# A change to a kernel

A Trainium2 kernel in raw Bass for eight cores. Each change is traced through the code before it is run; then its result is given, and at the end why.

## The inputs

From the reference program:

~~~python
kernel_name = 'mk_sandwich_d1_jaxref_4096_9d2f96'
def setup_inputs(seed: int = 0):
    np.random.seed(seed)
    _w = jnp.asarray
    def _L0_attn_setup():
        import jax, jax.numpy as jnp
        import numpy as np
        B, S, HID = (1, 2048, 4096)
        H, HK, D = (32, 8, 128)
        L = D // 4
        key = jax.random.key(seed)
        ks = jax.random.split(key, 7)
        s = 0.02
        return {'hidden_states': jax.random.normal(ks[0], (B, S, HID), jnp.float32), 'Wq': jax.random.normal(ks[1], (H * D, HID), jnp.float32) * s, 'Wk_down': jax.random.normal(ks[2], (HK * L, HID), jnp.float32) * s, 'Wv_down': jax.random.normal(ks[3], (HK * L, HID), jnp.float32) * s, 'Wk_up': jax.random.normal(ks[4], (HK * D, HK * L), jnp.float32) * s, 'Wv_up': jax.random.normal(ks[5], (HK * D, HK * L), jnp.float32) * s, 'Wo': jax.random.normal(ks[6], (HID, H * D), jnp.float32) * s}
    _L0_attn_in = _L0_attn_setup()
    def _L0_ffn_setup():
        import jax, jax.numpy as jnp
        import numpy as np
        N_EXPERTS = 28
        TOP_K = 2
        RANK = 8
        LORA_ALPHA = 16
        SCALING = LORA_ALPHA / RANK
        TEMP = 1.0
        key = jax.random.key(seed)
        ks = jax.random.split(key, 5)
        B, S, D_IN, D_OUT = (4, 2048, 4096, 4096)
        x = jax.random.normal(ks[0], (B, S, D_IN), dtype=jnp.float32)
        base_W = jax.random.normal(ks[1], (D_OUT, D_IN), dtype=jnp.float32) * (1.0 / np.sqrt(D_IN))
        gate_W = jax.random.normal(ks[2], (N_EXPERTS, D_IN), dtype=jnp.float32) * (1.0 / np.sqrt(D_IN))
        lora_A = jax.random.normal(ks[3], (N_EXPERTS, RANK, D_IN), dtype=jnp.float32) * (1.0 / np.sqrt(D_IN))
        lora_B = jax.random.normal(ks[4], (N_EXPERTS, D_OUT, RANK), dtype=jnp.float32) * 0.01
        return {'x': x, 'base_W': base_W, 'gate_W': gate_W, 'lora_A': lora_A, 'lora_B': lora_B}
    _L0_ffn_in = _L0_ffn_setup()
    _d = {
        "L0_attn_hidden_states": _L0_attn_in["hidden_states"],
        "L0_attn_Wq": _L0_attn_in["Wq"],
        "L0_attn_Wk_down": _L0_attn_in["Wk_down"],
        "L0_attn_Wv_down": _L0_attn_in["Wv_down"],
        "L0_attn_Wk_up": _L0_attn_in["Wk_up"],
        "L0_attn_Wv_up": _L0_attn_in["Wv_up"],
        "L0_attn_Wo": _L0_attn_in["Wo"],
        "L0_ffn_base_W": _L0_ffn_in["base_W"],
        "L0_ffn_gate_W": _L0_ffn_in["gate_W"],
        "L0_ffn_lora_A": _L0_ffn_in["lora_A"],
        "L0_ffn_lora_B": _L0_ffn_in["lora_B"],
    }
    _x0 = _d["L0_attn_hidden_states"]
    _d["L0_attn_hidden_states"] = jax.random.normal(jax.random.fold_in(jax.random.key(seed), 1), (2, 4096, 4096), dtype=_x0.dtype)
    del _x0
    return _d
~~~

## The kernel

This version passes the check below. Parts that the changes do not touch are left out, as marked.

~~~python
import math
import numpy as np
import concourse.bass as bass
import concourse.mybir as mybir
from concourse.bass_utils import run_bass_kernel_spmd
F32 = mybir.dt.float32
BF16 = mybir.dt.bfloat16
I32 = mybir.dt.int32
AF = mybir.ActivationFunctionType
AL = mybir.AluOpType
AX = mybir.AxisListType.X
SEQ = 4096
DM = 4096
EPS = 1e-5
SCALE = 1.0 / math.sqrt(128.0)
GSCALE = 2.0
NE = 28
KB = 1024
O_A = 16512
O_B = O_A + 64 * KB
O_C = O_B + 64 * KB
O_D = O_C + 32 * KB
O_E = O_D + 32 * KB
O_ONES, O_ID, O_B32, O_QRT, O_TRI, O_THR = O_E, O_E + 256, O_E + 512, O_E + 768, O_E + 832, O_E + 896
O_NCS = O_E + 928
O_SM = O_NCS + 160
O_BST = O_SM + 512
O_WS = O_BST + 384
O_R = O_WS + 1536
class T:
    pass
def tensors(nc):
    t = T()
    ein = lambda name, shape: nc.dram_tensor(name, shape, F32, kind="ExternalInput").ap()
# ... lines 35 to 46 left out
    t.OUT = nc.dram_tensor("OUT", [1024, DM], F32, kind="ExternalOutput").ap()
    t.RMD = nc.dram_tensor("RMD", [6, 2, 512], F32, kind="Internal").ap()
    internal = lambda name, shape, dt: nc.dram_tensor(name, shape, dt, kind="Internal").ap()
# ... lines 50 to 54 left out
    A = lambda name, shape, dt, off: nc.alloc_sbuf_tensor_at(name, shape, dt, offset=off)
# ... lines 56 to 107 left out
    t.PS = [nc.alloc_psum_tensor("ps%d" % i, [128, 1024], F32) for i in range(4)]
    S = nc.alloc_semaphore
# ... lines 110 to 120 left out
    t.ws_rdy = S("ws_rdy")
    t.qm_mm, t.cs_mm = S("qm_mm"), S("cs_mm")
    t.q_ev = S("q_ev")
    t.xt_mm, t.xc_rdy = S("xt_mm"), S("xc_rdy")
    t.ncs_rd = S("ncs_rd")
    t.tile_st = S("tile_st")
# ... lines 127 to 165 left out
def bank(t, b):
    return t.PS[b // 2][:, (b % 2) * 512:(b % 2 + 1) * 512]
def bank16(t, b):
    return bank(t, b).bitcast(BF16)
class Piece:
    def __init__(self, kt, q0, off, strip):
        self.kt, self.q0, self.n, self.off, self.strip = kt, q0, 512 - q0, off, strip
def half_units(half):
    units = []
    if half == 1:
        for i in range(8):
            units.append([Piece(2 * i, 0, 0, False), Piece(2 * i + 1, 0, 512, False)])
    k0 = 16 * half
    banks = [[0]] + [[i, 16 - i] for i in range(1, 8)]
    for b in range(0, 8, 2):
        unit = []
        for j in range(2):
            off = j * 512
            for k in banks[b + j]:
                unit.append(Piece(k0 + k, 32 * k, off, True))
                off += 512 - 32 * k
        units.append(unit)
    units.append([Piece(k0 + 8, 256, 0, True)])
    return units
UNITS = half_units(0) + half_units(1)
NU = len(UNITS)
NU0 = 5
ZB = {7: (0, 4), 14: (5, 12), 17: (13, 17)}
NZ = len(ZB)
NSLOT = 3
NPR = 16
LAG = 5
MASKED = [any(p.strip for p in u) for u in UNITS]
NMASK = sum(MASKED)
def zbatch(n):
    h, u = divmod(n, NU)
    return h * NZ + sum(u > hi for lo, hi in ZB.values())
def masks_to(n):
    h, u = divmod(n, NU)
    return h * NMASK + sum(MASKED[:u + 1])
def z_plan(half):
    load, out, first = [0] * 4, [], [True] * 4
    units = UNITS[:NU0] if half == 0 else UNITS[NU0:]
    for unit in units:
        mine = []
        for p in unit:
            if half == 0 and p.kt == 0:
                for g in range(4):
                    mine.append([p, g, True, False])
                first = [False] * 4
                continue
            g = min(range(4), key=lambda x: (load[x], x))
            mine.append([p, g, first[g], False])
            load[g] += p.n
            first[g] = False
        out.append(mine)
    seen = [False] * 4
    for mine in reversed(out):
        for m in reversed(mine):
            if not seen[m[1]]:
                m[3] = seen[m[1]] = True
    return out
ZPLAN = z_plan(0) + z_plan(1)
def entries():
    out = []
    pre = [("V", 0, i) for i in range(8)]
    for g in range(8):
        items = []
        if g < 7:
            items += [("K", g + 1, i) for i in range(4)]
            p = g // 2 + 1
            if p < 4:
                items += [("V", p, (g % 2) * 4 + i) for i in range(4)]
        for uu in range(4 * NU):
            h, u = g * 4 + uu // NU, uu % NU
            out.append(("S", h, u))
            if h == 0 and u < 6:
                out += [pre.pop(0) for _ in range(2 if u < 2 else 1)]
            if u in (4, 8) and items and h > 0:
                out.append(items.pop(0))
        if g == 0:
            out += items
    return out
ENT = entries()
INDEX = {e: i for i, e in enumerate(ENT)}
S_NO = {}
for _e in ENT:
    if _e[0] == "S":
        S_NO[_e] = len(S_NO)
LATE = 3
def spreads():
    out = {}
    for h in range(32):
        out[INDEX["S", h, 7] + 2] = 2 * h
        out[INDEX["S", h, 17] + 2] = 2 * h + 1
    return out
SPREAD = spreads()
def half_steps():
    out = {}
    def put(j, *what):
        out.setdefault(j, []).append(what)
    for h in range(32):
        put(INDEX["S", h, 4] + LATE, "o", h, 0)
        put(INDEX["S", h, 7] + LATE, "z", h, 0)
        put(INDEX["S", h, 17] + LATE, "o", h, 1)
        put(INDEX["S", h, 17] + LATE, "z", h, 1)
        for half, u in ((0, 7), (1, 17)):
            e = INDEX["S", h, u] + 2 + LATE
            put(e, "r", h, half, 0)
            put(e + 1, "r", h, half, 1)
            put(e + 2, "s", h, half)
    return out
STEPS = half_steps()
def pass_of(stage, half, oc):
    return stage * 16 + half * 8 + oc
TRANS = {pass_of(st, 1 - st, 1 + k): (4 * st + k) for st in range(2) for k in range(4)}
LORA = {pass_of(0, 1, 5): 0, pass_of(1, 0, 5): 1}
def weight_stream():
    out, freed, used = [], [], 0
    for p in range(32):
        stage, oc = p // 16, p % 8
        for q in range(4):
            out.append(("WO" if stage == 0 else "BW", oc * 4 + q))
            if stage == 0 and q == 3:
                freed.append(("y_mm", 4 * (p + 1)))
            else:
                used += 1
                freed.append(("w_mm", used))
            if p in LORA and q == 0:
                out += [("AG", 0), ("AG", 1)]
                used += 1
                freed += [("w_mm", used), ("h_mm", LORA[p] + 1)]
    return out, freed
STREAM, FREED = weight_stream()
FIRST = {}
for _n, _e in enumerate(STREAM):
    if _e[0] != "AG":
        FIRST[(len(FIRST) // 4, len(FIRST) % 4)] = _n
RAW = 5
SUMS = list(range(RAW)) + [32, 33, 34, 35]
SUM_NO = {k: n for n, k in enumerate(SUMS)}
def gpsimd_program(nc, t):
    g = nc.gpsimd
    g.iota(t.IOTI[:, 0:32], pattern=[[4, 32]], base=0, channel_multiplier=-1)
    g.iota(t.IOTI[:, 32:160], pattern=[[1, 128]], base=0, channel_multiplier=-1)
    g.drain()
    g.tensor_copy(t.IOTF[:], t.IOTI[:])
    g.drain().then_inc(t.iota_rdy, 1)
    for qt in range(4):
        for hd in range(2):
            g.dma_start(out=t.WQ[hd][:, qt * 1024:(qt + 1) * 1024],
                        in_=t.WQ4[hd][:, qt * 1024:(qt + 1) * 1024]).then_inc(t.wqq_ld[qt * 2 + hd], 16)
        for k in range(4):
            p = qt * 4 + k
            g.dma_start(out=t.XT[:, p * 2048:(p + 1) * 2048], in_=t.XTO[p]).then_inc(t.xt_ld[p], 16)
    def wq_released(hd):
        if hd < RAW:
            g.wait_ge(t.cw_mm, SUM_NO[hd] + 1)
        else:
            g.wait_ge(t.qm_mm, hd + 1)
    for hd in range(2, 32):
        if hd >= 3:
            wq_released(hd - 3)
        g.dma_start(out=t.WQ[hd % 3][:], in_=t.WQ4[hd]).then_inc(t.wq_ld[hd % 3], 16)
        if 6 <= hd < 30:
            n = hd - 6
            g.wait_ge(t.sq_mm, 32)
            if n >= 2:
                g.wait_ge(t.tile_st, n - 1)
            g.dma_start(out=t.XS[n % 2][:], in_=t.XB[n]).then_inc(t.xs_ld[n % 2], 16)
        if 25 <= hd < 28:
            g.dma_start(out=t.WKV[hd - 25][:], in_=t.WKVD4[hd - 25]).then_inc(t.wkv_ld[hd - 25], 16)
    wq_released(29)
    g.dma_start(out=t.WKV[3][:], in_=t.WKVD4[3]).then_inc(t.wkv_ld[3], 16)
    for n in range(24):
        if n < 7:
            g.wait_ge(t.xo_mm, n + 1)
        else:
            m = n - 7
            if m % 4 < 3:
                g.wait_ge(t.xr_mm, (m // 4) * 3 + m % 4 + 1)
            else:
                g.wait_ge(t.kv_mm, 8 + 4 * (m // 4 + 1))
        g.dma_start(out=t.XR[n % 7][:], in_=t.XTB[n]).then_inc(t.xr_ld[n % 7], 16)
        if n == 6:
            g.wait_ge(t.kv_mm, 8)
            g.dma_start(out=t.WUP[:], in_=t.WKUV[:]).then_inc(t.wup_ld, 16)
    for n in range(32):
        g.dma_start(out=t.WOC[n], in_=t.WO[n]).then_inc(t.woc_st[n // 4], 16)
    for tile in range(8):
        g.dma_start(out=t.XOC[tile], in_=t.XOWN[tile * 128:(tile + 1) * 128, :]).then_inc(t.xoc_st, 16)
    for k in range(2):
        g.dma_start(out=t.AGC[k], in_=t.AG[k]).then_inc(t.agc_st, 16)
    for oc in range(8):
        g.dma_start(out=t.BMC[oc], in_=t.BM[oc]).then_inc(t.bmc_st, 16)
    for n in range(32):
        g.dma_start(out=t.BWC[n], in_=t.BW[n]).then_inc(t.bwc_st[n // 4], 16)
    g.wait_ge(t.xoc_st, 128)
    g.wait_ge(t.z_mm, 32 * NZ)
    def residual(tile):
        if tile > 0:
            g.wait_ge(t.x1_rdy, tile)
        g.dma_start(out=t.XRA[:], in_=t.XOC[tile]).then_inc(t.xa_ld, 16)
    def reload(tile):
        if tile < 2:
            g.wait_ge(t.x1_rdy, 8)
        else:
            g.wait_ge(t.out_rdy, 2 * (tile - 1))
        g.wait_ge(t.x1_st[tile], 16)
        g.dma_start(out=t.X1R[tile % 2][:], in_=t.X1D[tile]).then_inc(t.x1_ld[tile % 2], 16)
    def store(tile):
        for hf in range(2):
            g.wait_ge(t.out_rdy, 2 * tile + hf + 1)
            g.dma_start(out=t.OUT[tile * 128:(tile + 1) * 128, hf * 2048:(hf + 1) * 2048],
                        in_=t.OSTA[hf][:]).then_inc(t.outa_st[hf], 16)
    residual(0)
    for tile in range(4):
        residual(tile + 1)
        g.wait_ge(t.x1_rdy, tile + 1)
        g.dma_start(out=t.X1D[tile], in_=t.Y[tile][:]).then_inc(t.x1_st[tile], 16)
    for tile in range(5, 8):
        residual(tile)
    reload(0)
    reload(1)
    for tile in range(4):
        store(tile)
        if tile < 2:
            reload(tile + 2)
    for hf in range(2):
        g.wait_ge(t.outa_st[hf], 64)
def tensor_program(nc, t):
    pe = nc.tensor
    def chunk_sums(k, b):
        w = t.WQ[k % 3] if k < 32 else t.WKV[k - 32]
        for m in range(8):
            grp = m % 4
            mm = pe.matmul(bank(t, b)[grp * 32:(grp + 1) * 32, :], t.ONES[:, 0:32],
                           w[:, m * 512:(m + 1) * 512], start=(m < 4), stop=(m >= 4))
        mm.then_inc(t.cw_mm, 1)
    def column_sum(k, out):
        n = SUM_NO[k]
        pe.wait_ge(t.ws_rdy, n + 1)
        ws = t.WSH[:, (n % 2) * 256:(n % 2 + 1) * 256]
        pe.matmul(out, ws[:, 0:128], t.B32[:, 0:1], start=True, stop=False)
        pe.matmul(out, ws[:, 128:256], t.B32[:, 0:1], start=False, stop=True).then_inc(t.cs_mm, 1)
    def squares(c):
        pe.wait_ge(t.sq_rdy, c + 1)
        for e in range(2):
            mm = pe.matmul(bank(t, 6 + e), t.ONES[:], t.SQ[c % 4][:, e * 512:(e + 1) * 512],
                           start=(c == 0), stop=(c == 31))
        mm.then_inc(t.sq_mm, 1)
    pe.wait_ge(t.const_rdy, 1)
    for c in range(32):
        if c % 8 == 0:
            pe.wait_ge(t.wqq_ld[c // 8 * 2], 16)
            pe.wait_ge(t.wqq_ld[c // 8 * 2 + 1], 16)
        if c % 2 == 0:
            pe.wait_ge(t.xt_ld[c // 2], 16)
        for hd in range(2):
            for e in range(2):
                mm = pe.matmul(bank(t, 2 * hd + e), t.WQ[hd][:, c * 128:(c + 1) * 128],
                               t.XT[:, c * 1024 + e * 512:c * 1024 + (e + 1) * 512],
                               start=(c == 0), stop=(c == 31))
            if c == 31:
                mm.then_inc(t.qm_mm, 1)
        for e in range(2):
            mm = pe.matmul(bank(t, 4 + e), t.ONES[:],
                           t.XT[:, c * 1024 + e * 512:c * 1024 + (e + 1) * 512],
                           start=(c == 0), stop=(c == 31))
        if c == 31:
            mm.then_inc(t.own_mm, 1)
        if c > 0:
            squares(c - 1)
    squares(31)
    def q_product(hd, c, e):
        b0 = (4, 0, 2)[(hd - 2) % 3]
        return pe.matmul(bank(t, b0 + e), t.WQ[hd % 3][:, c * 128:(c + 1) * 128],
                         t.XT[:, c * 1024 + e * 512:c * 1024 + (e + 1) * 512],
                         start=(c == 0), stop=(c == 31))
    def q_ready(hd):
        pe.wait_ge(t.wq_ld[hd % 3], 16 * (hd // 3 + (1 if hd % 3 == 2 else 0)))
    pe.wait_ge(t.mean_rd, 1)
    q_ready(2)
    for c in range(32):
        for e in range(2):
            mm = q_product(2, c, e)
        if c == 31:
            mm.then_inc(t.qm_mm, 1)
        if c == 7:
            pe.wait_ge(t.var_rd, 1)
            chunk_sums(0, 6)
            chunk_sums(1, 7)
        if c == 23:
            column_sum(0, bank(t, 6)[:, 0:1])
            column_sum(1, bank(t, 7)[:, 0:1])
    pe.wait_ge(t.q_ev, 1)
    chunk_sums(2, 6)
    pe.wait_ge(t.q_ev, 2)
    q_ready(3)
    q_ready(4)
    for c in range(32):
        for hd in (3, 4):
            for e in range(2):
                mm = q_product(hd, c, e)
            if c == 31:
                mm.then_inc(t.qm_mm, 1)
            elif hd == 4:
                mm.then_inc(t.xt_mm, 1)
        if c == 7:
            column_sum(2, bank(t, 6)[:, 0:1])
    chunk_sums(3, 7)
    pe.wait_ge(t.q_ev, 3)
    chunk_sums(4, 6)
    for hd in range(RAW, 32):
        pe.wait_ge(t.q_ev, hd - 2)
        q_ready(hd)
        for c in range(32):
            if hd == RAW:
                pe.wait_ge(t.xc_rdy, c + 1)
            for e in range(2):
                mm = q_product(hd, c, e)
            if c == 31:
                mm.then_inc(t.qm_mm, 1)
            if hd == RAW and c == 23:
                column_sum(3, bank(t, 7)[:, 0:1])
                column_sum(4, bank(t, 6)[:, 0:1])
            if hd >= 28 and c == 15:
                column_sum(hd + 4, bank(t, 6 + hd % 2)[:, 0:1])
        if 27 <= hd < 31:
            cg = hd - 27
            if cg >= 2:
                pe.wait_ge(t.ncs_rd, cg - 1)
            pe.wait_ge(t.wkv_ld[cg], 16)
            chunk_sums(32 + cg, 6 + cg % 2)
    def own_down(c, e, cg):
        mm = pe.matmul(bank(t, e * 4 + cg), t.WKV[cg][:, c * 128:(c + 1) * 128],
                       t.XT[:, c * 1024 + e * 512:c * 1024 + (e + 1) * 512],
                       start=(c == 0), stop=(c == 31))
        if c == 31:
            mm.then_inc(t.kv_mm, 1)
        return mm
    pe.wait_ge(t.q_ev, 31)
    for c in range(8):
        for e in range(2):
            for cg in range(2):
                own_down(c, e, cg)
    pe.wait_ge(t.q_ev, 33)
    pe.wait_ge(t.ncs_rd, 4)
    for c in range(8):
        for e in range(2):
            for cg in range(2, 4):
                mm = own_down(c, e, cg)
        if c % 4 == 3:
            mm.then_inc(t.xo_mm, 1)
    for c in range(8, 24):
        for e in range(2):
            for cg in range(4):
                mm = own_down(c, e, cg)
        if c % 4 == 3:
            mm.then_inc(t.xo_mm, 1)
    for e in range(2):
        for c in range(24, 32):
            for cg in range(4):
                mm = own_down(c, e, cg)
            if e == 1 and c == 27:
                mm.then_inc(t.xo_mm, 1)
    def k_item(a, b, ps):
        for j2 in range(2):
            for pair in range(2):
                kc = ((2 * b + j2) * 4 + pair) * 512
                mm = pe.matmul(ps[:, j2 * 512:(j2 + 1) * 512],
                               t.WUP[:, pair * 1024 + a * 128:pair * 1024 + (a + 1) * 128],
                               t.KCV[:, kc:kc + 512], start=(pair == 0), stop=(pair == 1))
        mm.then_inc(t.k_mm, 1)
    for i in range(6):
        for c in range(32):
            n = i * 4 + c // 8
            if c % 8 == 0:
                pe.wait_ge(t.xr_ld[n % 7], 16 * (n // 7 + 1))
            for cg in range(4):
                if c == 0:
                    pe.wait_ge(t.kv_ev, i * 4 + cg + 1)
                mm = pe.matmul(bank(t, (i % 2) * 4 + cg), t.WKV[cg][:, c * 128:(c + 1) * 128],
                               t.XR[n % 7][:, (c % 8) * 512:(c % 8 + 1) * 512],
                               start=(c == 0), stop=(c == 31))
                if c == 31:
                    mm.then_inc(t.kv_mm, 1)
            if c % 8 == 7 and c < 31:
                mm.then_inc(t.xr_mm, 1)
            if i == 5 and c in (15, 19, 23, 27):
                b = (c - 15) // 4
                if b == 0:
                    pe.wait_ge(t.wup_ld, 16)
                    pe.wait_ge(t.kv_ev, 28)
                if b >= 2:
                    pe.wait_ge(t.ka_ev, b - 1)
                k_item(0, b, t.PS[b % 2])
    def k_ready(a, n):
        pe.wait_ge(t.ka_ev, a * 4 + n)
    def v_ready(p, n):
        if p == 0:
            pe.wait_ge(t.va_ev, min(n, 4))
            if n > 4:
                pe.wait_ge(t.vd_ev, n - 4)
        else:
            pe.wait_ge(t.va_ev, 4 + (p - 1) * 8 + n)
    def slot_free(j):
        if j < 2:
            pe.wait_ge(t.ka_ev, 3 + j)
            return
        if j < 3:
            pe.wait_ge(t.kv_ev, 30)
            return
        kind, a, b = ENT[j - NSLOT]
        if kind == "S":
            pe.wait_ge(t.exp_rdy, S_NO[ENT[j - NSLOT]] + 1)
        elif kind == "K":
            k_ready(a, b + 1)
        else:
            v_ready(a, b + 1)
    def front(j):
        kind, a, b = ENT[j]
        ps = t.PS[j % NSLOT]
        slot_free(j)
        if kind == "S":
            gk = a // 4
            half = 0 if b < NU0 else 1
            k_ready(gk, max(p.kt for p in UNITS[b]) // 8 + 1)
            for p in UNITS[b]:
                q = (half * 32 + a) * 512
                mm = pe.matmul(ps[:, p.off:p.off + p.n], t.KF[gk % 2][:, p.kt * 128:(p.kt + 1) * 128],
                               t.Q[:, q + p.q0:q + 512], start=True, stop=True)
            mm.then_inc(t.s_mm, 1)
        elif kind == "K":
            k_item(a, b, ps)
        else:
            if a == 0:
                pe.wait_ge(t.kv_ev, 28 + b // 2 + 1)
            for tl in range(4):
                for pair in range(2):
                    kc = (b * 4 + 2 + pair) * 512 + tl * 128
                    mm = pe.matmul(ps[:, tl * 256:(tl + 1) * 256], t.KCV[:, kc:kc + 128],
                                   t.WUP[:, 2048 + pair * 1024 + a * 256:2048 + pair * 1024 + (a + 1) * 256],
                                   start=(pair == 0), stop=(pair == 1))
            mm.then_inc(t.v_mm, 1)
    def zsum(h, lo, hi):
        half = 0 if hi < NU0 else 1
        if lo in (0, NU0):
            if 2 * h + half > 0:
                pe.wait_ge(t.n_rd, 2 * h + half)
            else:
                pe.wait_ge(t.kv_ev, 32)
        for u in range(lo, hi + 1):
            buf = t.P[(h * NU + u) % NPR]
            for p, grp, first, last in ZPLAN[u]:
                st = t.QRT if (half == 0 and p.kt == 0) else t.ONES
                mm = pe.matmul(bank(t, 7)[grp * 32:(grp + 1) * 32, p.q0:512], st[:, 0:32],
                               buf[:, p.off:p.off + p.n], start=first, stop=last)
        mm.then_inc(t.z_mm, 1)
    def back(i):
        kind, h, u = ENT[i]
        if kind != "S":
            return
        n, gk, half = h * NU + u, h // 4, 0 if u < NU0 else 1
        if MASKED[u]:
            pe.wait_ge(t.msk_rdy, masks_to(n))
        else:
            pe.wait_ge(t.exp_rdy, n + 1)
        v_ready(gk // 2, max(p.kt for p in UNITS[u]) // 4 + 1)
        if u in (0, NU0):
            if 2 * h + half > 0:
                pe.wait_ge(t.o_cp, 2 * h + half)
            else:
                pe.wait_ge(t.kv_ev, 31)
        for k, p in enumerate(UNITS[u]):
            v0 = p.kt * 256 + (gk % 2) * 128
            mm = pe.matmul(bank(t, 6)[:, p.q0:512], t.VF[(gk // 2) % 2][:, v0:v0 + 128],
                           t.P[n % NPR][:, p.off:p.off + p.n],
                           start=(u in (0, NU0) and k == 0),
                           stop=(u in (NU0 - 1, NU - 1) and k == len(UNITS[u]) - 1))
        if u in (NU0 - 1, NU - 1):
            mm.then_inc(t.o_mm, 1)
        if u in ZB:
            zsum(h, *ZB[u])
    def spread(m):
        pe.wait_ge(t.z_cp, m + 1)
        pe.matmul(bank(t, 7), t.B32[:], t.ZS[m % 2][:], start=True, stop=True).then_inc(t.n_mm, 1)
# ... lines 653 to 660 left out
    def wload(n):
        pe.wait_ge(t.w_ld[n % 4], 16 * (n // 4 + 1))
    def transposes(tile, b0):
        pe.wait_ge(t.x1_rdy, tile + 1)
        for k in range(4):
            for c8 in range(8):
                c = k * 8 + c8
                tp = pe.transpose(bank16(t, b0 + k)[:, c8 * 128:(c8 + 1) * 128],
                                  t.Y[tile][:, c * 128:(c + 1) * 128], t.IDENT[:])
            tp.then_inc(t.tp_mm, 1)
    def lora_rows(half, n, b0):
        pe.wait_ge(t.tpa_ev, 8 * half + 8)
        pe.wait_ge(t.tpv_ev, 8 * half + 8)
        for k in range(2):
            wload(n + k)
            for tt in range(4):
                for c in range(16):
                    q = (half * 32 + k * 16 + c) * 512
                    mm = pe.matmul(bank(t, b0 + tt)[:, 0:252], t.Q[:, q + tt * 128:q + (tt + 1) * 128],
                                   t.W[(n + k) % 4][:, c * 252:(c + 1) * 252],
                                   start=(k == 0 and c == 0), stop=(k == 1 and c == 15))
            if k == 0:
                mm.then_inc(t.w_mm, 1)
        mm.then_inc(t.h_mm, 1)
    def gated_rows(half, b0):
        pe.wait_ge(t.hs_rdy, half * 4 + 4)
        for tt in range(4):
            pe.transpose(bank16(t, b0)[:, 512 + tt * 128:512 + (tt + 1) * 128],
                         t.HS[tt][:, 0:128], t.IDENT[:])
            tp = pe.transpose(bank16(t, b0 + 1)[0:96, 512 + tt * 128:512 + (tt + 1) * 128],
                              t.HS[tt][:, 128:224], t.IDENT[:])
        tp.then_inc(t.hst_mm, 1)
# ... lines 693 to 708 left out
    def others_evicted(p):
        if p <= 16:
            pe.wait_ge(t.y_ev, 4 * p)
        else:
            pe.wait_ge(t.f_ev, 4 * (p - 16))
    def product(p, c, tt):
        half = p // 8 % 2
        q = (half * 32 + c) * 512 + tt * 128
        return pe.matmul(bank(t, p % 2 * 4 + tt), t.Q[:, q:q + 128],
                         t.W[FIRST[p, c // 8] % 4][:, (c % 8) * 512:(c % 8 + 1) * 512],
                         start=(c == 0), stop=(c == 31 and p < 16))
    def lora_out(p, tt):
        half, b = p // 8 % 2, (p - 16) % 2
        if tt == 0:
            pe.wait_ge(t.bm_ld[b], 16 * ((p - 16) // 2 + 1))
        q = half * 512 + tt * 128
        pe.matmul(bank(t, p % 2 * 4 + tt), t.HST[:, q:q + 128], t.BMS[b][:, 0:512], start=False, stop=False)
        pe.matmul(bank(t, p % 2 * 4 + tt), t.HST[0:96, 1024 + q:1024 + q + 128], t.BMS[b][0:96, 512:1024],
                  start=False, stop=True).then_inc(t.f_mm, 1)
    for p in range(31):
        other = (1 - p % 2) * 4
        for c in range(32):
            if c % 8 == 0:
                wload(FIRST[p, c // 8])
            if p == 0 and (c == 0 or c >= 28):
                pe.wait_ge(t.on_rdy, 2 * max(c, 27) + 1)
            if p == 0 and c == 4:
                spread(63)
            for tt in range(4):
                if c == 0:
                    evicted(p, tt)
                mm = product(p, c, tt)
                if c == 31 and p < 16:
                    mm.then_inc(t.y_mm, 1)
            if c % 8 == 7 and (c < 31 or p >= 16):
                mm.then_inc(t.w_mm, 1)
            if p in TRANS and c == 8:
                others_evicted(p)
                transposes(TRANS[p], other)
            if p in LORA and c == 7:
                others_evicted(p)
                lora_rows(LORA[p], FIRST[p, 0] + 1, other)
            if p in LORA and c == 26:
                gated_rows(LORA[p], other)
        if p >= 16:
            for tt in range(4):
                lora_out(p, tt)
    for tt in range(4):
        evicted(31, tt)
        for c in range(32):
            if tt == 0 and c % 8 == 0:
                wload(FIRST[31, c // 8])
            product(31, c, tt)
        lora_out(31, tt)
def vector_program(nc, t):
    v = nc.vector
    v.memset(t.ONES[:], 1.0)
    v.memset(t.B32[:], 1.0 / 32.0)
    v.memset(t.QRT[:], 0.25)
    v.wait_ge(t.iota_rdy, 1)
    v.wait_ge(t.thr_ld, 16)
    v.tensor_single_scalar(t.IDENT[:], t.IOTF[:, 32:160], 0.0, AL.is_equal)
    v.tensor_single_scalar(t.TRI[:], t.IOTF[:, 0:32], t.THR[:, 0:1], AL.is_ge)
    v.drain().then_inc(t.const_rdy, 1)
    def weight_sums(k, b):
        n = SUM_NO[k]
        v.wait_ge(t.cw_mm, n + 1)
        if n >= 2:
            v.wait_ge(t.cs_mm, n - 1)
        hi = t.WSH[:, (n % 2) * 256:(n % 2) * 256 + 128]
        lo = t.WSH[:, (n % 2) * 256 + 128:(n % 2) * 256 + 256]
        v.drain()
        v.tensor_reduce(t.WSUM[:], bank(t, b).rearrange("p (c f) -> p f c", c=4, f=128), axis=AX, op=AL.add)
        v.drain()
        v.tensor_copy(hi, t.WSUM[:])
        v.drain()
        v.tensor_tensor(lo, t.WSUM[:], hi, AL.subtract).then_inc(t.ws_rdy, 1)
    def own_statistics():
        v.wait_ge(t.own_mm, 1)
        for e in range(2):
            op = v.tensor_single_scalar(t.MROWN[:, e * 512:(e + 1) * 512], bank(t, 4 + e), 1.0 / DM, AL.mult)
        op.then_inc(t.mean_rd, 1)
        v.drain().then_inc(t.mean_rd, 1)
        for e in range(2):
            m = t.MROWN[:, e * 512:(e + 1) * 512]
            v.tensor_tensor(t.TMP[e][:], m, m, AL.mult)
        v.wait_ge(t.sq_mm, 32)
        for e in range(2):
            op = v.tensor_scalar(t.ROWN[:, e * 512:(e + 1) * 512], bank(t, 6 + e), 1.0 / DM, EPS,
                                 AL.mult, AL.add)
        op.then_inc(t.var_rd, 1)
        v.drain()
        for e in range(2):
            r = t.ROWN[:, e * 512:(e + 1) * 512]
            v.tensor_tensor(r, r, t.TMP[e][:], AL.subtract)
        v.drain().then_inc(t.own_var, 1)
        v.wait_ge(t.own_sd, 1)
        v.reciprocal(t.ROWN[:], t.ROWN[:])
        v.drain()
    qv = t.Q[:].rearrange("p (h n i e) -> p h n i e", h=2, n=32, i=256, e=2)
    def q_banks(hd):
        b0 = hd * 2 if hd < 2 else (4, 0, 2)[(hd - 2) % 3]
        v.wait_ge(t.qm_mm, hd + 1)
        return [bank(t, b0 + e) for e in range(2)]
    def q_evict_raw(hd):
        ps = q_banks(hd)
        v.wait_ge(t.cs_mm, SUM_NO[hd] + 1)
        ncs = t.NCS[:, hd:hd + 1]
        v.drain()
        v.tensor_single_scalar(ncs, bank(t, 6 + hd % 2)[:, 0:1], -1.0, AL.mult)
        v.drain()
        for e in range(2):
            v.scalar_tensor_tensor(t.TMP[e][:], t.MROWN[:, e * 512:(e + 1) * 512], ncs, ps[e], AL.mult, AL.add)
        v.drain()
        for e in range(2):
            op = v.tensor_tensor(qv[:, :, hd, :, e], t.TMP[e][:].rearrange("p (h i) -> p h i", h=2, i=256),
                                 t.ROWN[:, e * 512:(e + 1) * 512].rearrange("p (h i) -> p h i", h=2, i=256),
                                 AL.mult)
        op.then_inc(t.q_ev, 1)
    def q_evict(hd):
        ps = q_banks(hd)
        for e in range(2):
            op = v.tensor_tensor(qv[:, :, hd, :, e], ps[e].rearrange("p (h i) -> p h i", h=2, i=256),
                                 t.ROWN[:, e * 512:(e + 1) * 512].rearrange("p (h i) -> p h i", h=2, i=256),
                                 AL.mult)
        op.then_inc(t.q_ev, 1)
    def centre(c):
        if c < 31:
            v.wait_ge(t.xt_mm, c + 1)
        else:
            v.wait_ge(t.qm_mm, RAW)
        x = t.XT[:, c * 1024:(c + 1) * 1024]
        v.tensor_tensor(x, x, t.MROWN[:], AL.subtract).then_inc(t.xc_rdy, 1)
    def tile_statistics(n):
        i, t4 = n // 4, n % 4
        v.drain()
        v.wait_ge(t.xs_ld[n % 2], 16 * (n // 2 + 1))
        for k in range(8):
            op = v.bn_stats(t.BST[:, k * 6:(k + 1) * 6], t.XS[n % 2][:, k * 512:(k + 1) * 512])
        op.then_inc(t.tile_st, 1)
        v.drain()
        v.bn_aggr(t.SM[:, i * 20 + t4 * 2:i * 20 + t4 * 2 + 2], t.BST[:, 0:48])
        if t4 == 3:
            v.drain()
            var = t.SM[:, i * 20:i * 20 + 8].rearrange("p (t k) -> p t k", t=4, k=2)[:, :, 1]
            v.tensor_single_scalar(t.SM[:, i * 20 + 8:i * 20 + 12], var, EPS, AL.add
                                   ).then_inc(t.var4_rdy, 1)
    def tile_factors(i):
        sm = t.SM[:, i * 20:(i + 1) * 20]
        mean = sm[:, 0:8].rearrange("p (t k) -> p t k", t=4, k=2)[:, :, 0]
        v.wait_ge(t.sd4_rdy, i + 1)
        v.reciprocal(sm[:, 12:16], sm[:, 8:12])
        v.drain()
        v.tensor_tensor(sm[:, 16:20], mean, sm[:, 12:16], AL.mult)
        v.drain().then_inc(t.rm_rdy, 1)
    own_statistics()
    weight_sums(0, 6)
    weight_sums(1, 7)
    q_evict_raw(0)
    q_evict_raw(1)
    weight_sums(2, 6)
    for c in range(12):
        centre(c)
    q_evict_raw(2)
    for c in range(12, 32):
        centre(c)
    weight_sums(3, 7)
    weight_sums(4, 6)
    for hd in range(6, 33):
        n = hd - 6
        if hd == 6:
            q_evict_raw(3)
            q_evict_raw(4)
        if 28 <= hd < 32:
            weight_sums(hd + 4, 6 + hd % 2)
        if n < 24:
            tile_statistics(n)
        if n % 4 == 0 and 4 <= n <= 24:
            tile_factors(n // 4 - 1)
        q_evict(hd - 1)
        if 28 <= hd < 32:
            v.wait_ge(t.cs_mm, SUM_NO[hd + 4] + 1)
            v.tensor_single_scalar(t.NCS[:, hd + 4:hd + 5], bank(t, 6 + hd % 2)[:, 0:1], -1.0, AL.mult
                                   ).then_inc(t.ncs_rd, 1)
    v.drain().then_inc(t.q_ev, 1)
    kcv = t.KCV[:].rearrange("p (s r q) -> p s r q", s=8, r=4, q=512)
    for k in range(32):
        cg = k % 4
        if k < 8:
            e, uv, b = k // 4, (k // 4) * 4, k
            r, mr = t.ROWN[:, e * 512:(e + 1) * 512], None
        else:
            i = (k - 8) // 4
            uv, b = (1, 2, 3, 5, 6, 7)[i], (i % 2) * 4 + cg
            r, mr = t.RBLK[i % 2][:, 0:512], t.RBLK[i % 2][:, 512:1024]
            v.wait_ge(t.rb_ld[i % 2], 16 * (i // 2 + 1))
        tmp = t.TMP[k % 2]
        v.wait_ge(t.kv_mm, k + 1)
        if k == 0:
            v.drain()
        if mr is not None:
            v.tensor_tensor(tmp[:], bank(t, b), r, AL.mult)
            v.drain()
        pb = (uv % 2) * 64
        for s2 in range(2):
            rows = slice(s2 * 64, s2 * 64 + 64)
            out = kcv[pb:pb + 64, 2 * cg + s2, uv // 2, :]
            if mr is None:
                op = v.tensor_tensor(out, bank(t, b)[rows, :], r[rows, :], AL.mult)
            else:
                op = v.scalar_tensor_tensor(out, mr[rows, :], t.NCS[rows, 32 + cg:33 + cg], tmp[rows, :],
                                            AL.mult, AL.add)
        op.then_inc(t.kv_ev, 1)
    def mask(h, u):
        n = h * NU + u
        v.wait_ge(t.exp_rdy, n + 1)
        buf = t.P[n % NPR]
        offs = [p.off for p in UNITS[u]]
        groups = [[o for o in offs if o < 512], [o for o in offs if o >= 512]]
        for grp in groups:
            if not grp:
                continue
            if len(grp) == 1:
                op = v.tensor_tensor(buf[:, grp[0]:grp[0] + 32], buf[:, grp[0]:grp[0] + 32], t.TRI[:], AL.mult)
            else:
                step = grp[1] - grp[0]
                two = bass.AP(buf[:].tensor, buf[:].offset + grp[0],
                              [list(buf[:].ap[0]), [step, 2], [1, 32]])
                tri = t.TRI[:].rearrange("p (o k) -> p o k", o=1, k=32).broadcast_to([128, 2, 32])
                op = v.tensor_tensor(two, two, tri, AL.mult)
        op.then_inc(t.msk_rdy, 1)
    def item_evict(j, kind, a, b):
        if kind == "V" and a == 0 and b >= 4:
            v.wait_ge(t.v_mm, b + 1)
            v.tensor_copy(t.VF[0][:, b * 1024:(b + 1) * 1024], t.PS[j % NSLOT][:, 0:1024]).then_inc(t.vd_ev, 1)
    def half_step(what, h, half, part=0):
        m = 2 * h + half
        if what == "o":
            v.wait_ge(t.o_mm, m + 1)
            v.drain()
            v.tensor_copy(t.OSB[half][:], bank(t, 6)).then_inc(t.o_cp, 1)
        elif what == "z":
            v.wait_ge(t.z_mm, zbatch(h * NU + (NU0 - 1 if half == 0 else NU - 1)) + 1)
            if m >= 2:
                v.wait_ge(t.n_mm, m - 1)
            v.tensor_copy(t.ZS[half][:], bank(t, 7)).then_inc(t.z_cp, 1)
        elif what == "r":
            v.wait_ge(t.n_mm, m + 1)
            if part == 0:
                v.drain()
            cols = slice(part * 256, (part + 1) * 256)
            op = v.reciprocal(t.RZ[:, cols], bank(t, 7)[:, cols])
            if part == 1:
                op.then_inc(t.n_rd, 1)
        else:
            q = (half * 32 + h) * 512
            v.drain()
            v.tensor_tensor(t.Q[:, q:q + 512], t.OSB[half][:], t.RZ[:], AL.mult).then_inc(t.on_rdy, 1)
    for j in range(max(STEPS) + 1):
        if j < len(ENT):
            kind, a, b = ENT[j]
            if kind != "S":
                item_evict(j, kind, a, b)
            elif MASKED[b]:
                mask(a, b)
        for step in STEPS.get(j, []):
            half_step(*step)
    def y_statistics(p):
        half, oc = p // 8, p % 8
        for tt in range(4):
            tile = half * 4 + tt
            v.wait_ge(t.y_ev, p * 4 + tt + 1)
            v.bn_stats(t.BSTY[:, tile * 48 + oc * 6:tile * 48 + oc * 6 + 6],
                       t.Y[tile][:, oc * 512:(oc + 1) * 512])
    def f_statistics(p, tt):
        half, oc = p // 8 % 2, p % 8
        tile = half * 4 + tt
        v.wait_ge(t.f_ev, (p - 16) * 4 + tt + 1)
        v.bn_stats(t.BSTY[:, tile * 48 + oc * 6:tile * 48 + oc * 6 + 6],
                   t.F[tile][:, oc * 512:(oc + 1) * 512])
    def group(no):
        return t.SM[:, (no % 5) * 24:(no % 5) * 24 + 24]
    def aggregate(no, tiles):
        sm = group(no)
        v.drain()
        for k, tile in enumerate(tiles):
            v.bn_aggr(sm[:, k * 2:k * 2 + 2], t.BSTY[:, tile * 48:(tile + 1) * 48])
        v.drain()
        n = len(tiles)
        return sm, sm[:, 0:2 * n].rearrange("p (t k) -> p t k", t=n, k=2)[:, :, 1]
    def shift(no, n):
        sm = group(no)
        v.wait_ge(t.ls_rdy, no + 1)
        v.reciprocal(sm[:, 16:16 + n], sm[:, 12:12 + n])
        v.drain()
        mean = sm[:, 0:2 * n].rearrange("p (t k) -> p t k", t=n, k=2)[:, :, 0]
        v.scalar_tensor_tensor(sm[:, 20:20 + n], mean, -1.0, sm[:, 16:16 + n], AL.mult, AL.mult)
        v.drain()
        return sm[:, 20:20 + n]
    def y_norm_factors(no, half):
        sm, var = aggregate(no, range(half * 4, half * 4 + 4))
        v.tensor_single_scalar(sm[:, 8:12], var, EPS, AL.add).then_inc(t.lv_rdy, 1)
        bias = shift(no, 4)
        if half == 0:
            v.wait_ge(t.mx_ld, 32)
        v.tensor_tensor(bias, bias, t.MX8[:, half * 4:half * 4 + 4], AL.subtract).then_inc(t.lr_rdy, 1)
    def add_residual(tile):
        v.wait_ge(t.yn_rdy, tile + 1)
        v.wait_ge(t.xa_ld, 16 * (tile + 1))
        for hf in range(2):
            cols = slice(hf * 2048, (hf + 1) * 2048)
            op = v.tensor_tensor(t.Y[tile][:, cols], t.Y[tile][:, cols], t.XRA[:, cols], AL.add)
        op.then_inc(t.x1_rdy, 1)
    def x1_statistics(no, tile):
        v.drain()
        for k in range(8):
            v.bn_stats(t.BST[:, k * 6:k * 6 + 6], t.Y[tile][:, k * 512:(k + 1) * 512])
        v.drain()
        v.bn_aggr(group(no)[:, tile % 4 * 2:tile % 4 * 2 + 2], t.BST[:, 0:48])
        if tile % 4 == 3:
            sm = group(no)
            v.drain()
            var = sm[:, 0:8].rearrange("p (t k) -> p t k", t=4, k=2)[:, :, 1]
            v.tensor_single_scalar(sm[:, 8:12], var, EPS, AL.add)
            v.drain().then_inc(t.lv_rdy, 1)
            v.tensor_single_scalar(t.VE8[:, tile - 3:tile + 1], sm[:, 8:12], EPS, AL.mult)
    def x1_scale(no, half):
        v.wait_ge(t.ls_rdy, no + 1)
        v.reciprocal(t.R8[:, half * 4:half * 4 + 4], group(no)[:, 12:16])
    def ut_evict(tile, b0):
        half, tt = tile // 4, tile % 4
        ut = t.Q[:].rearrange("p (h c q) -> p h c q", h=2, c=32, q=512)
        for k in (1, 3):
            v.wait_ge(t.tp_mm, tile * 4 + k + 1)
            v.tensor_copy(ut[:, half, k * 8:(k + 1) * 8, tt * 128:(tt + 1) * 128],
                          bank16(t, b0 + k).rearrange("p (c q) -> p c q", c=8, q=128)).then_inc(t.tpv_ev, 1)
# ... lines 1045 to 1082 left out
    def inside(p):
        other = (1 - p % 2) * 4
        if p in TRANS:
            ut_evict(TRANS[p], other)
            if TRANS[p] % 4 == 0:
                x1_scale(1 + 2 * (p // 16), p // 16)
        if p in LORA:
            gate(LORA[p], other)
    def f_norm_factors(no, tiles):
        sm, var = aggregate(no, tiles)
        n = len(tiles)
        v.tensor_tensor(sm[:, 8:8 + n], var, t.VE8[:, tiles[0]:tiles[0] + n], AL.add).then_inc(t.lv_rdy, 1)
    def f_norm_shift(no, tiles):
        bias = shift(no, len(tiles))
        v.tensor_tensor(bias, bias, t.MX8[:, tiles[0]:tiles[0] + len(tiles)], AL.add).then_inc(t.lr_rdy, 1)
# ... lines 1098 to 1148 left out
def scalar_program(nc, t):
# ... lines 1150 to 1164 left out
    for j, (kind, a, b) in enumerate(ENT):
        if kind == "K":
# ... lines 1167 to 1169 left out
            s.activation(t.KF[a % 2][:, b * 1024:(b + 1) * 1024], t.PS[j % NSLOT][:, 0:1024], AF.Copy
                         ).then_inc(t.ka_ev, 1)
        if kind == "V" and (a > 0 or b < 4):
            s.wait_ge(t.v_mm, a * 8 + b + 1)
            if a >= 2:
# ... lines 1175 to 1186 left out
    def y_evict(p):
        half, oc = p // 8, p % 8
        for tt in range(4):
            s.wait_ge(t.y_mm, p * 4 + tt + 1)
            s.activation(t.Y[half * 4 + tt][:, oc * 512:(oc + 1) * 512], bank(t, p % 2 * 4 + tt),
                         AF.Identity).then_inc(t.y_ev, 1)
    def f_evict(p, tt):
        half, oc = p // 8 % 2, p % 8
        tile = half * 4 + tt
        s.wait_ge(t.f_mm, (p - 16) * 4 + tt + 1)
        if p == 16:
            s.wait_ge(t.x1_st[tile], 16)
        s.activation(t.F[tile][:, oc * 512:(oc + 1) * 512], bank(t, p % 2 * 4 + tt), AF.Identity
                     ).then_inc(t.f_ev, 1)
    def group(no):
        return t.SM[:, (no % 5) * 24:(no % 5) * 24 + 24]
    def sd(no, n):
        sm = group(no)
        s.wait_ge(t.lv_rdy, no + 1)
        s.activation(sm[:, 12:12 + n], sm[:, 8:8 + n], AF.Sqrt).then_inc(t.ls_rdy, 1)
    def y_norm(no, tile):
        sm, k = group(no), tile % 4
        s.wait_ge(t.lr_rdy, 1 + tile // 4)
        s.activation(t.Y[tile][:], t.Y[tile][:], AF.Identity, bias=sm[:, 20 + k:21 + k],
                     scale=sm[:, 16 + k:17 + k]).then_inc(t.yn_rdy, 1)
    def f_norm(no, tile):
        sm, k = group(no), tile % 4 if tile < 4 else 0
        s.wait_ge(t.lr_rdy, 3 if tile < 4 else tile)
        for hf in range(2):
            cols = slice(hf * 2048, (hf + 1) * 2048)
            s.activation(t.F[tile][:, cols], t.F[tile][:, cols], AF.Identity, bias=sm[:, 20 + k:21 + k],
                         scale=sm[:, 16 + k:17 + k]).then_inc(t.fn_rdy, 1)
    def ut_evict(tile, b0):
        half, tt = tile // 4, tile % 4
        ut = t.Q[:].rearrange("p (h c q) -> p h c q", h=2, c=32, q=512)
        for k in (0, 2):
            s.wait_ge(t.tp_mm, tile * 4 + k + 1)
            s.activation(ut[:, half, k * 8:(k + 1) * 8, tt * 128:(tt + 1) * 128],
                         bank16(t, b0 + k).rearrange("p (c q) -> p c q", c=8, q=128), AF.Identity
                         ).then_inc(t.tpa_ev, 1)
    def inside(p):
        other = (1 - p % 2) * 4
        if p in TRANS:
            ut_evict(TRANS[p], other)
            if TRANS[p] % 4 == 0:
                sd(1 + 2 * (p // 16), 4)
        if p in LORA:
            s.wait_ge(t.gx_rdy, LORA[p] + 1)
            s.activation(t.EX[:], t.EX[:], AF.Exp).then_inc(t.ge_rdy, 1)
# ... lines 1236 to 1280 left out
    def freed(n):
        kind, count = FREED[n]
        if kind == "y_mm":
            sp.wait_ge(t.y_mm, count)
        elif kind == "h_mm":
            sp.wait_ge(t.h_mm, count)
        else:
            sp.wait_ge(t.w_mm, count)
    def lora_b(k):
        if k == 0:
            sp.wait_ge(t.bmc_st, 128)
            sp.wait_ge(t.on_rdy, 64)
        if k >= 2:
            sp.wait_ge(t.f_mm, 4 * (k - 1))
        sp.dma_start(out=t.BMS[k % 2][:], in_=t.BMC[k % 8]).then_inc(t.bm_ld[k % 2], 16)
# ... lines 1296 to 1320 left out
def build(nc):
    t = tensors(nc)
    gpsimd_program(nc, t)
    tensor_program(nc, t)
    vector_program(nc, t)
    scalar_program(nc, t)
    sync_program(nc, t)
def _weights(inputs):
# ... lines 1329 to 1332 left out
    C = np.ascontiguousarray
# ... lines 1334 to 1338 left out
    AG = C(ag.reshape(2, 16, 128, 252).transpose(0, 2, 1, 3).reshape(2, 128, 16 * 252))
    bm = np.zeros((256, DM), np.float32)
    bm[0:224, :] = lB.transpose(1, 0, 2).reshape(DM, 224).T
    BM = C(bm.reshape(2, 128, 8, 512).transpose(2, 1, 0, 3).reshape(8, 128, 1024))
    return dict(WKVD4=WKVD4, WQ4=WQ4, WO=moving(Wo), BW=moving(bW), AG=AG, BM=BM)
def _up_weights(inputs, j):
    out = []
    for k in ("L0_attn_Wk_up", "L0_attn_Wv_up"):
        w = np.asarray(inputs[k], np.float32).T.reshape(4, 64, 1024)
        w = w[[(j + u) % 4 for u in range(4)]]
        out.append(w.reshape(2, 128, 1024))
    return np.ascontiguousarray(np.stack(out).transpose(2, 0, 1, 3).reshape(128, 4096))
def _tokens(xb, j):
    C = np.ascontiguousarray
# ... lines 1353 to 1369 left out
    for core in range(8):
# ... lines 1371 to 1376 left out
    for core in range(8):
# ... lines 1378 to 1380 left out
~~~

## The check

Each version is built for the chip and then run in the instruction-level simulator with its race detector on. The run must end, and the outputs must be finite and agree with the reference within bounds. A version can fail by a data race, a semaphore race, a deadlock, NaN or inf, wrong values, a read of memory that it has not written, or a refusal by the build. The simulator fills memory that was never written with NaN and refuses most reads of bytes that still belong to an earlier tile.

## Change 1, to the kernel above

~~~diff
--- before.py
+++ after.py
@@ -473,22 +473,33 @@
                 mm.then_inc(t.xt_mm, 1)
         if c == 7:
             column_sum(2, bank(t, 6)[:, 0:1])
-    chunk_sums(3, 7)
+            chunk_sums(3, 7)
+        if c == 28:
+            column_sum(3, bank(t, 7)[:, 0:1])
     pe.wait_ge(t.q_ev, 3)
     chunk_sums(4, 6)
-    for hd in range(RAW, 32):
+    for half in range(2):
+        for hd in (5, 6):
+            if half == 0:
+                pe.wait_ge(t.q_ev, hd - 2)
+                q_ready(hd)
+            for c in range(half * 16, half * 16 + 16):
+                if hd == 5:
+                    pe.wait_ge(t.xc_rdy, c + 1)
+                for e in range(2):
+                    mm = q_product(hd, c, e)
+                if c == 31:
+                    mm.then_inc(t.qm_mm, 1)
+        if half == 0:
+            column_sum(4, bank(t, 6)[:, 0:1])
+    for hd in range(7, 32):
         pe.wait_ge(t.q_ev, hd - 2)
         q_ready(hd)
         for c in range(32):
-            if hd == RAW:
-                pe.wait_ge(t.xc_rdy, c + 1)
             for e in range(2):
                 mm = q_product(hd, c, e)
             if c == 31:
                 mm.then_inc(t.qm_mm, 1)
-            if hd == RAW and c == 23:
-                column_sum(3, bank(t, 7)[:, 0:1])
-                column_sum(4, bank(t, 6)[:, 0:1])
             if hd >= 28 and c == 15:
                 column_sum(hd + 4, bank(t, 6 + hd % 2)[:, 0:1])
         if 27 <= hd < 31:
@@ -870,15 +881,16 @@
     for c in range(12):
         centre(c)
     q_evict_raw(2)
-    for c in range(12, 32):
+    weight_sums(3, 7)
+    for c in range(12, 22):
         centre(c)
-    weight_sums(3, 7)
+    q_evict_raw(3)
     weight_sums(4, 6)
+    for c in range(22, 32):
+        centre(c)
+    q_evict_raw(4)
     for hd in range(6, 33):
         n = hd - 6
-        if hd == 6:
-            q_evict_raw(3)
-            q_evict_raw(4)
         if 28 <= hd < 32:
             weight_sums(hd + 4, 6 + hd % 2)
         if n < 24:
~~~

### Trace

1. Hunks in order.
 - Tensor, heads 3 and 4: `chunk_sums(3, 7)` moves from after the loop to its `c == 7` trip. `column_sum(3, bank(t, 7)[:, 0:1])` comes in at `c == 28`. Touches bank 7, `WQ[0]`, `cw_mm`, `ws_rdy`, `cs_mm`.
 - Tensor, heads 5 and 6: interleaved in two halves of 16 chunks, with `column_sum(4, ...)` between the halves. Touches banks 4, 5, 0, 1, 6, `WQ[2]`, `WQ[0]`, `XT`, `xc_rdy`, `q_ev`, `qm_mm`.
 - Tensor, heads 7 to 31: the old loop without its head-5 branches.
 - Vector: `weight_sums(3, 7)` now follows `q_evict_raw(2)`. `q_evict_raw(3)` and `weight_sums(4, 6)` follow `centre(21)`. `q_evict_raw(4)` follows `centre(31)`. Touches `TMP`, `NCS`, `WSH`, `Q`, banks 6 and 7.

2. Bank 7 at the moved `chunk_sums(3, 7)`. Question: is the earlier column sum of head 1 still unread there? Before the heads 3 and 4 loop stands `pe.wait_ge(t.q_ev, 2)`. The vector queue issues `op.then_inc(t.q_ev, 1)` for head 1 after its `v.tensor_single_scalar(ncs, bank(t, 6 + hd % 2)[:, 0:1], ...)`, with drains between. The read is over, so the bank is free.

3. Bank 7 at `c == 28`. `column_sum(3)` waits `ws_rdy` of 4. That increment hangs on the last instruction of `weight_sums(3, 7)`, after the drained reduction of bank 7. Vector needs `xt_mm` 12 (chunk 11), then `cs_mm` 3 (`column_sum(2)` at `c == 7`) and `qm_mm` 3 for `q_evict_raw(2)`, then `cw_mm` 4 from chunk 7. All of that is issued by TensorE before chunk 28, so the wait can be met.

4. `cw_mm` has a second reader, and the meaning of its fourth count has moved. GpSimd has
 `if hd < RAW: g.wait_ge(t.cw_mm, SUM_NO[hd] + 1)`
 and in the loop `wq_released(hd - 3)` followed by `g.dma_start(out=t.WQ[hd % 3][:], in_=t.WQ4[hd])`.
 By hand: trip 3 waits `cw_mm` 1 and loads head 3 into `WQ[0]`; trip 4 waits 2 and loads `WQ[1]`; trip 5 waits 3 and loads `WQ[2]`; trip 6 waits `SUM_NO[3] + 1` = 4 and loads head 6 into `WQ[6 % 3]` = `WQ[0]`. Question: does `cw_mm` of 4 still say that head 3 is finished with `WQ[0]`?

5. Before the change, `chunk_sums(3, 7)` stood after all 32 trips. The tensor-engine page of the Trainium skill says that matmuls start and complete in program order. Its increment, on the last matmul of the sum, therefore implied that every `q_product(3, c, e)` had completed.
 Now the sum is issued within trip 7. After it come trips 8 to 31, each with
 `pe.matmul(bank(t, b0 + e), t.WQ[hd % 3][:, c * 128:(c + 1) * 128], ...)`
 for head 3, which reads columns 1024 to 4095 of `WQ[0]`. The fourth increment says only that chunks 0 to 7 and the sum itself are done.

6. Is there another wait that would hold the DMA back? In trip 6 only `wq_released(3)` stands before the `dma_start`. The `sq_mm` wait and the `XS` load come after it. In trip 5 only `wq_released(2)` stands before its load, and that needs `cw_mm` 3, issued before the heads 3 and 4 loop. No `qm_mm` wait applies, since that branch serves heads from 5 up. Head 3's `qm_mm` increment comes at `c == 31`, and GpSimd does not wait on it here.
 So the load of the whole `WQ[0]` may start from chunk 7 on, while 24 chunks of head 3 have still to read it. The write is unordered with those reads: a write-after-read race on SBUF. If the DMA lands early, head 3 would be multiplied by head 6's weights.

7. Can TensorE's later waits order it after all? The wait at `c == 28` is on `ws_rdy`, which depends on Vector only. Nothing in chunks 8 to 31 depends on the load of head 6, and nothing in the load depends on those chunks. The two accesses are concurrent in both directions, whatever the timing.

8. `WQ[1]` and `WQ[2]` by comparison. `chunk_sums(4, 6)` remains after the loop, so `cw_mm` 5 still implies head 4 is done. `WQ[2]` is released for head 5 by `cw_mm` 3, issued after head 2's loop; for head 8 by `qm_mm` 6, which the last matmul of head 5 gives in half 1. Neither slot has the fault of `WQ[0]`.

9. Heads 5 and 6, first half. Head 5 uses banks 4 and 5, with `q_ev` 3 showing head 2 evicted. Head 6 uses banks 0 and 1, waiting `q_ev` 4. Vector reaches `q_evict_raw(3)` after `centre(21)`, needing `xt_mm` 22, `qm_mm` 4 and `cs_mm` 4, all issued by the end of the previous loop. There is no cycle.
 Head 6 takes no `xc_rdy` wait, but head 5 waited up to 16 in half 0 and up to 32 in half 1 on the same queue, which covers its chunks.

10. `column_sum(4)` waits `ws_rdy` 5, from `weight_sums(4, 6)`. That needs `cw_mm` 5 and `cs_mm` 3, both issued before half 0. Bank 6 was released by `q_ev` 3 before `chunk_sums(4, 6)`. `q_evict_raw(4)` then needs `cs_mm` 5 and `qm_mm` 5, and comes after `centre(31)`, whose `qm_mm` wait is `RAW` = 5. Head 7 waits `q_ev` 5. This chain ends.

11. `qm_mm` counts: head 5's last chunk in half 1 gives 6, head 6's gives 7, in issue order, so `q_banks(5)` and `q_banks(6)` wait on the right values. `WSH` slot 1 is rewritten by `weight_sums(3)` after `cs_mm` 2, and slot 0 by `weight_sums(4)` after `cs_mm` 3. `TMP` is reused behind drains in `q_evict_raw`. `centre` for chunk c waits on head 4's matmul of chunk c, issued after head 3's, so `XT` is free of raw readers.

12. Weighing. No deadlock or operand rule appears in the printed lines. The one fault is the early release of `WQ[0]`: `cw_mm` 4 is counted at chunk 7 of head 3, and GpSimd takes it as leave to overwrite weights that chunks 8 to 31 still read. It is unordered on every schedule, so a race report is forecast ahead of any wrong values that might follow. The unseen parts of `tensors` and `sync_program` do not bear on these two queues' order here.

Verdict before the run: it fails with a data race (chance of passing: 3 in 100).

### Result

The version failed with a data race.

~~~text
RaceCondition: Single-core race (core 0)
WRITE(WQ0_69) without proper synchronization with prior op READ(WQ0_69) which is PE instruction #392, but this WRITE is only synchronized with PE instructions through #390. The current op is SDMA packets on SWDGE queue 0 (qPoolDynamic) engines 0,1,2,3,4,5,6,7,8,9,10,11,12,13,14,15 (#28 on engine 0).
Prior Instruction I-963 :  PE Matmult out=[dt.float32@ps0_set+512:[[1024, 128], [1, 512]]] in=[dt.bfloat16@XT_43_set+8704:[[32768, 128], [1, 512]], dt.bfloat16@WQ0_69_set+1024:[[4096, 128], [1, 128]]] start_tensor_calc=False stop_tensor_calc=False tile_size=(128, 128) tile_position=(0, 0) 
Current Instruction I-192 :  PL DMACopy out=[dt.bfloat16@WQ0_69_set:[[4096, 128], [1, 4096]]] in=[dt.float32@WQ4_set+3145728:[[4096, 128], [1, 4096]]] queue=qPoolDynamic mode=Copy oob_is_err=True cce_op=AluOpType.bypass single_packet=False ant_dge_precooked=False  update:S[wq_ld0]+=16
~~~

## Trying a fix

Steps 4 to 6 found this fault. The read, PE #392, is head 3's chunk 8 (`WQ0` column 1024) into `ps0`+512; the write is head 6's load (3145728 = 6 x 524288), ordered only through PE #390. The release needs `qm_mm` 4, which keeps the early sum.

~~~diff
--- before.py
+++ after.py
@@ -320,5 +320,5 @@
             g.dma_start(out=t.XT[:, p * 2048:(p + 1) * 2048], in_=t.XTO[p]).then_inc(t.xt_ld[p], 16)
     def wq_released(hd):
-        if hd < RAW:
+        if hd < RAW and hd != 3:
             g.wait_ge(t.cw_mm, SUM_NO[hd] + 1)
         else:
~~~

For head 3 the else branch waits `qm_mm` 4, given by its last matmul, after `chunk_sums(3, 7)` and all its products in queue order. Heads 0, 1, 2 and 4 keep sums that follow their products. The new wait could only deadlock if chunks 8 to 31 or Vector's work up to `weight_sums(3, 7)` needed head 6's load or a later GpSimd load, and none does. A second fault in the reordered Vector chain or a left-out reader is the remaining risk, and a small one. Chance of passing: 92 in 100.

The patched version passed the check.

The run confirms that waiting for `qm_mm` 4 closes the race and that the rest of change 1, never tested alone, passes with it in the simulator; the patched version was not run on a chip. The patch cures the fault. Every hunk of the change stays. Head 6's load loses only its overlap with head 3's remaining products, which was the race itself.

## Why change 1 failed

A weight slot may be refilled only after its last reader. The rule rests on the code's slot reuse and on the message. In the passing kernel the sum stood after the loop, and TensorE completes matmuls in program order, so `cw_mm` 4 covered all of head 3. A chip would be exposed too: the overview page of the Trainium skill calls unsynchronised concurrent access to one memory a real hazard.

The trace in hindsight. The forecast was right. Step 5 decided it: "The fourth increment says only that chunks 0 to 7 and the sum itself are done". Step 6 added the check that no `qm_mm` wait stands before head 6's load. The failing run bears out steps 4 to 7 and reports one pair only, so by itself it leaves the closures on deadlock and banks in steps 9 to 11 untested. The patched version keeps that order, and its pass is consistent with them. Steps 4 to 7 lean on no left-out lines.

To carry over. When an instruction that carries a semaphore increment is moved earlier in its engine's queue, list every wait on that count on every queue, here those in Vector's `weight_sums` and GpSimd's `wq_released`, and check which reads and writes the count used to imply and no longer does.
